# A change to a kernel

A Trainium2 kernel in raw Bass. Each change is traced through the code before it is run; then its result is given, and at the end why.

## The inputs

From the reference program:

~~~python
kernel_name = 'mk_seq_postln_d1_jaxref_r8_72d564'
_drawn_inputs = setup_inputs
def setup_inputs(seed: int=0):
    np.random.seed(seed)
    _w = jnp.asarray
    def _L0_attn_setup():
        import jax, jax.numpy as jnp
        import numpy as np
        EMBED_DIM = 256
        NUM_HEADS = 16
        HEAD_DIM = EMBED_DIM // NUM_HEADS
        BASE = 10000.0
        def rotate_half(x):
            half = x.shape[-1] // 2
            x1, x2 = (x[..., :half], x[..., half:])
            return jnp.concatenate([-x2, x1], axis=-1)
        def apply_rope(x, base=BASE):
            S, Dh = (x.shape[-2], x.shape[-1])
            inv_freq = 1.0 / base ** (jnp.arange(0, Dh, 2, dtype=jnp.float32) / Dh)
            t = jnp.arange(S, dtype=jnp.float32)
            freqs = jnp.einsum('i,j->ij', t, inv_freq)
            emb = jnp.concatenate([freqs, freqs], axis=-1)
            return x * jnp.cos(emb) + rotate_half(x) * jnp.sin(emb)
        key = jax.random.key(seed)
        ks = jax.random.split(key, 9)
        B, S, D = (2, 256, EMBED_DIM)
        xavier = lambda k, shape: jax.random.uniform(k, shape, jnp.float32, -1.0, 1.0) * float(np.sqrt(6.0 / (shape[0] + shape[1])))
        return {'x': jax.random.normal(ks[0], (B, S, D), jnp.float32), 'q_w': xavier(ks[1], (D, D)), 'k_w': xavier(ks[2], (D, D)), 'v_w': xavier(ks[3], (D, D)), 'q_b': jnp.zeros((D,), jnp.float32), 'k_b': jnp.zeros((D,), jnp.float32), 'v_b': jnp.zeros((D,), jnp.float32), 'out_w': xavier(ks[4], (D, D)), 'out_b': jnp.zeros((D,), jnp.float32)}
    _L0_attn_in = _L0_attn_setup()
    def _L0_ffn_setup():
        import jax, jax.numpy as jnp
        import numpy as np
        B, S, H, E, I, TOPK = (1, 128, 256, 16, 128, 2)
        SCALE = 1.0
        key = jax.random.key(seed)
        k0, k1, k2, k3 = jax.random.split(key, 4)
        hidden_states = jax.random.normal(k0, (B, S, H), dtype=jnp.float32)
        gate_w = jax.random.normal(k1, (E, H), dtype=jnp.float32) * 0.02
        gate_up_proj = jax.random.normal(k2, (E, H, 2 * I), dtype=jnp.float32) / np.sqrt(H)
        down_proj = jax.random.normal(k3, (E, I, H), dtype=jnp.float32) / np.sqrt(I)
        return {'hidden_states': hidden_states, 'gate_w': gate_w, 'gate_up_proj': gate_up_proj, 'down_proj': down_proj}
    _L0_ffn_in = _L0_ffn_setup()
    _d = {'L0_attn_x': _L0_attn_in['x'], 'L0_attn_q_w': _L0_attn_in['q_w'], 'L0_attn_k_w': _L0_attn_in['k_w'], 'L0_attn_v_w': _L0_attn_in['v_w'], 'L0_attn_q_b': _L0_attn_in['q_b'], 'L0_attn_k_b': _L0_attn_in['k_b'], 'L0_attn_v_b': _L0_attn_in['v_b'], 'L0_attn_out_w': _L0_attn_in['out_w'], 'L0_attn_out_b': _L0_attn_in['out_b'], 'L0_ffn_gate_w': _L0_ffn_in['gate_w'], 'L0_ffn_gate_up_proj': _L0_ffn_in['gate_up_proj'], 'L0_ffn_down_proj': _L0_ffn_in['down_proj']}
    _x0 = _d['L0_attn_x']
    _d['L0_attn_x'] = jax.random.normal(jax.random.fold_in(jax.random.key(seed), 1), (16, 256, 256), dtype=_x0.dtype)
    del _x0
    return _d
def setup_inputs(seed=0):
    import zlib
    import numpy as np
    out = dict(_drawn_inputs(seed))
    spreads = {'L0_attn_q_b': (0.0, 0.1),
     'L0_attn_k_b': (0.0, 0.1),
     'L0_attn_v_b': (0.0, 0.1),
     'L0_attn_out_b': (0.0, 0.1)}
    factors = {}
    for name, (base, spread) in spreads.items():
        noise = np.random.default_rng([zlib.crc32(name.encode()), seed]).standard_normal(out[name].shape)
        drawn = base * np.exp(spread * noise) if base else spread * noise
        out[name] = jnp.asarray(drawn.astype(out[name].dtype))
    for name, factor in factors.items():
        out[name] = (out[name] * factor).astype(out[name].dtype)
    return out
~~~

## The kernel

This version passes the check below. Parts that the changes do not touch are left out, as marked.

~~~python
from contextlib import ExitStack
import concourse.bass as bass
import numpy as np
from concourse import mybir
ALU = mybir.AluOpType
ACT = mybir.ActivationFunctionType
AX = mybir.AxisListType
F32 = mybir.dt.float32
BF16 = mybir.dt.bfloat16
F16 = mybir.dt.float16
I32 = mybir.dt.int32
P = 128
B, S, D = 16, 256, 256
H, DH = 16, 16
E, I, TOPK = 16, 128, 2
TOK = B * S
TILES = TOK // P
KC = D // P
ST = S // P
EPS = 1e-5
SCALE = float(DH) ** -0.5
NBLK = (TOK * TOPK + E * (P - 1)) // P
NBLK += NBLK % 2
# ... lines 24 to 29 stand in the diff
_at = 0
for _name, _n in (("ident", P), ("before", P), ("cos", ST * P), ("sin", ST * P), ("rev", E), ("full", TILES),
                  ("lower", E * E), ("iota", P), ("blocks", NBLK), ("token", TILES)):
    CONST[_name] = (_at, _at + _n)
    _at += _n
NCONST = _at
UNITS = [
    (0, "qk0", 0), (0, "pv0", 3), (0, "lg", 5), (0, "mt3", 3),
# ... lines 38 to 45 left out
NAMES = [u[1] for u in UNITS]
LAG = {u[1]: u[2] for u in UNITS}
BANK = {name: n % 2 for n, name in enumerate(NAMES)}
# ... lines 49 to 60 left out
def build(nc, x, xT, wqkT, wvT, woT, gateT, bqk, bv, bo, gup, down, const, out):
# ... lines 62 to 68 left out
    with ExitStack() as ctx:
        def sb(name, shape, dt=F32):
            return ctx.enter_context(nc.sbuf_tensor(name, shape, dt))
        def sem(name):
            return ctx.enter_context(nc.semaphore(name))
        cst = sb("cst", [P, NCONST])
        def c(name):
            a, b = CONST[name]
            return cst[:, a:b]
        ident16 = sb("ident16", [P, P], BF16)
        before16 = sb("before16", [P, P], BF16)
        ones16 = sb("ones16", [P, P], BF16)
        iota16 = sb("iota16", [P, P], F16)
        blocks16 = sb("blocks16", [P, NBLK], F16)
# ... lines 83 to 97 left out
        planes = sb("planes", [P, 2, ST, 3, 2 * D], BF16)
        planesT = sb("planesT", [P, 4, 3, S], BF16)
        stacks = sb("stacks", [P, 2, 2, 2, 8, S], BF16)
        V = sb("V", [P, 2, ST, H, 32])
# ... lines 102 to 107 left out
        attn = sb("attn", [P, ST, D])
        attnT = sb("attnT", [P, KC, S])
        y = sb("y", [P, ST, D])
# ... lines 111 to 113 left out
        rstd = sb("rstd", [P, ST])
        x1 = sb("x1", [P, 2, ST, D])
        x1T = sb("x1T", [P, KC, S])
        logits = sb("logits", [P, TILES, E])
        wgu = sb("wgu", [P, KC, E, 2 * I])
        late = stacks[:].rearrange("p a b c h t -> p (a b c h t)").bitcast(F32)
        wgu_flat = wgu[:].rearrange("p c e f -> p c (e f)")
# ... lines 121 to 133 stand in the diff
        w_top = sb("w_top", [P, 2, TILES])
        chosen16 = sb("chosen16", [P, TILES, E], BF16)
        counts = sb("counts", [P, 4, E])
        slot_f = sb("slot_f", [P, 2, TILES])
# ... lines 138 to 151 stand in the diff
        interT = sb("interT", [P, 2, P])
        yb = sb("yb", [P, 4, D])
        slot_cur = sb("slot_cur", [P, 2, TOPK, GT], I32)
        z = sb("z", [P, 2, GT, D])
        z_stats = sb("z_stats", [P, 2, GT, 6])
        z_moments = sb("z_moments", [P, 2, GT, 2])
        z_var = sb("z_var", [P, 2, GT])
        z_rs = sb("z_rs", [P, 2, GT])
        ps_score = ctx.enter_context(nc.psum_tensor("ps_score", [P, 2, 4, S], F32))
        ps_max = ctx.enter_context(nc.psum_tensor("ps_max", [P, 2, ST, S], F32))
        ps_unit = ctx.enter_context(nc.psum_tensor("ps_unit", [P, 2, 512], F32))
        s_const, s_wqk, s_w, s_experts = (sem("const_loaded"), sem("qk_weights_loaded"), sem("weights_loaded"),
                                          sem("experts_loaded"))
        s_setup, s_setup_pool = sem("setup_vector"), sem("setup_pool")
        s_xqk = [sem(f"xT_qk_loaded{u}") for u in range(2)]
        s_xv = [sem(f"xT_v_loaded{u}") for u in range(2)]
        s_xn = [sem(f"xn_loaded{u}") for u in range(2)]
        s_stack = [sem(f"stack_half_loaded{u}") for u in range(2)]
        s_mrows = [sem(f"max_rows_loaded{g}") for g in range(4)]
        s_x1_out = sem("x1_written")
        filled = {n: sem(f"filled_{n}") for n in NAMES}
        emptied = {n: sem(f"emptied_{n}") for n in NAMES}
        s_score, s_exp = sem("score_pair_filled"), sem("exp_pair_done")
        s_max, s_red = sem("max_head_filled"), sem("max_head_reduced")
        s_mhi, s_mpl = sem("max_high_plane"), sem("max_planes_done")
        s_rope = sem("rope_step")
        s_xb, s_inv = sem("x_with_bias"), sem("sums_inverted")
        s_stats, s_mom, s_ve, s_rstd, s_x1 = (sem("ln_stats"), sem("ln_moments"), sem("ln_var_eps"),
# ... lines 180 to 187 stand in the diff
        s_it, s_ite = sem("interT_filled"), sem("interT_emptied")
        s_y, s_ye = sem("block_y_filled"), sem("block_y_emptied")
        s_ys = [sem(f"block_y_written{u}") for u in range(4)]
        s_slc, s_yt = sem("slots_copied"), [[sem(f"y_gathered{u}_{n}") for n in range(GT)] for u in range(2)]
        s_x1b = [sem(f"x1_reloaded{u}") for u in range(2)]
        s_z, s_zs, s_zm, s_zv, s_zr, s_o = (sem("z_step"), sem("z_stats"), sem("z_moments"), sem("z_var_eps"),
                                            sem("z_rstd"), sem("out_done"))
        s_out = [sem(f"out_written{u}") for u in range(2)]
        def unit(name, dt=F32):
            bank = ps_unit[:, BANK[name], :]
            return bank if dt == F32 else bank.bitcast(dt)
        def wait_bank(pe, i, name):
            n = NAMES.index(name)
            for back in range(1, len(UNITS) * (MAXLAG + 2)):
# ... lines 202 to 204 left out
                if BANK[other] == BANK[name] and runs(turn, LAG[other]):
                    if isinstance(turn, int) and turn < 0:
                        return
                    pe.wait_ge(emptied[other], turn - LAG[other] + 1)
                    return
        def is_filled(engine, i, name):
            engine.wait_ge(filled[name], i - LAG[name] + 1)
        def was_emptied(engine, i, name):
# ... lines 213 to 218 stand in the diff
        X = AX.X
        block = ctx.enter_context(nc.Block())
        @block.sync
        def _(sp):
            sp.dma_start(xT_qk[:, 0], xT_c[:, :, 0:S]).then_inc(s_xqk[0], 16)
            sp.dma_start(wqk[:], wqkT.rearrange("(c p) n -> p c n", p=P)).then_inc(s_wqk, 16)
            sp.dma_start(bqk_sb[:], bqk).then_inc(s_wqk, 16)
            sp.dma_start(cst[:], const).then_inc(s_const, 16)
            for dst, src in ((wv[:], wvT.rearrange("(c p) n -> p c n", p=P)),
                             (wo[:], woT.rearrange("(c p) n -> p c n", p=P)),
                             (gw[:], gateT.rearrange("(c p) n -> p c n", p=P)), (bv_sb[:], bv), (bo_sb[:], bo)):
                sp.dma_start(dst, src).then_inc(s_w, 16)
            def stack_plane(b, u, hh, l):
                for j in range(3 - l):
                    at = STACK_AT[j] + l * DH
                    sp.dma_start(stacks[at:at + DH, u, 0, hh], planesT[:, hh, l, :]).then_inc(s_stack[hh], 16)
                for r in range(3 - l):
                    at = STACK_AT[l] + r * DH
                    sp.dma_start(stacks[at:at + DH, u, 1, hh], planesT[:, 2 + hh, l, :]).then_inc(s_stack[hh], 16)
            def body(i, u):
                if runs(i + 1, 0):
                    if not isinstance(i, int) or i >= 1:
                        sp.wait_ge(filled["qk1"], i)
                    sp.dma_start(xT_qk[:, 1 - u], xT_c[:, :, bass.ds((i + 1) * S, S)]).then_inc(s_xqk[1 - u], 16)
                if runs(i, 1):
                    if not isinstance(i, int) or i >= 3:
                        sp.wait_ge(filled["vv"], i - 2)
                    sp.dma_start(xT_v[:, 1 - u], xT_c[:, :, bass.ds((i - 1) * S, S)]).then_inc(s_xv[1 - u], 16)
                if runs(i, 3):
                    if not isinstance(i, int) or i >= 5:
                        sp.wait_ge(s_xb, i - 4)
                    sp.dma_start(xn[:, 1 - u], x_t[:, bass.ds((i - 3) * ST, ST), :]).then_inc(s_xn[1 - u], 16)
                if runs(i, 1):
                    for l in range(3):
                        was_emptied(sp, i, f"tp{l}")
                        if l == 0 and runs(i, 3):
                            sp.wait_ge(s_score, 8 * (i - 3) + 4)
                        stack_plane(i - 1, 1 - u, 0, l)
                    if runs(i, 3):
                        sp.wait_ge(s_score, 8 * (i - 3) + 8)
                    for l in range(3):
                        stack_plane(i - 1, 1 - u, 1, l)
                if runs(i, 4):
                    sp.wait_ge(s_x1, ST * (i - 4) + ST)
                    sp.dma_start(x1_t[:, bass.ds((i - 4) * ST, ST), :], x1[:, u]).then_inc(s_x1_out, 16)
                if isinstance(i, int) and i == 2:
                    for chunk in range(KC):
                        sp.dma_start(wgu[:, chunk], gup[:, chunk * P:(chunk + 1) * P, :].rearrange("e p f -> p e f")
                                     ).then_inc(s_experts, 16)
                if isinstance(i, int) and i == B + 2:
                    sp.wait_ge(s_score, 8 * B)
                    sp.dma_start(wdn, down.rearrange("e p h -> p e h")).then_inc(s_experts, 16)
            iterations(sp, body)
            with sp.Fori(0, NBLK // 4) as trip:
                for u in range(4):
                    b = 4 * trip + u
                    sp.wait_ge(s_ye, b + 1)
                    sp.dma_start(ys_t[:, bass.ds(b, 1), :], yb[:, u:u + 1, :]).then_inc(s_ys[u], 16)
            def reload(g, u):
                sp.dma_start(x1b[:, u], x1_t[:, bass.ds(GT * g, GT), :]).then_inc(s_x1b[u], 16)
# ... lines 279 to 285 stand in the diff
                for u in range(2):
                    g = 2 * trip + u
                    sp.wait_ge(s_z, 2 * GT * g + 2 * GT)
                    reload(g + 2, u)
                    store(g, u)
            store(GROUPS - 2, 0)
            for n in range(0, GT, 2):
                t = TILES - GT + n
                sp.wait_ge(s_o, t + 2)
                sp.dma_start(out_t[:, t:t + 2, :], o[:, 1, n:n + 2]).then_inc(s_out[1], 16)
            sp.wait_ge(s_out[0], 16 * GROUPS // 2)
            sp.wait_ge(s_out[1], 16 * (GROUPS // 2 - 1 + GT // 2))
        @block.gpsimd
        def _(pool):
# ... lines 300 to 305 left out
            def rope(i, u, t):
# ... lines 307 to 315 left out
                pool.wait_ge(emptied[f"qk{t}"], i + 1)
                pool.tensor_tensor(a4, q4, cos, ALU.mult).then_inc(s_rope, 1)
                for lo, other in ((0, h), (h, 0)):
                    pool.tensor_tensor(b4[:, :, lo:lo + h], q4[:, :, other:other + h],
                                       sin[:, lo:lo + h].unsqueeze(1).to_broadcast([P, 4, h]),
                                       ALU.mult).then_inc(s_rope, 1)
                pool.wait_ge(s_rope, n + 3)
                pool.tensor_tensor(rope_a[:], rope_a[:], rope_b[:], ALU.add).then_inc(s_rope, 1)
# ... lines 324 to 327 left out
                pool.tensor_scalar(planes[:, u, t, 0], rope_a[:], 1.0, 0.0, ALU.mult, ALU.add).then_inc(s_rope, 1)
                pool.wait_ge(s_rope, n + 5)
                pool.tensor_tensor(rope_b[:], rope_a[:], planes[:, u, t, 0], ALU.subtract).then_inc(s_rope, 1)
                pool.wait_ge(s_rope, n + 6)
                apart(pool)
                pool.tensor_scalar(planes[:, u, t, 1], rope_b[:], 1.0, 0.0, ALU.mult, ALU.add).then_inc(s_rope, 1)
                pool.wait_ge(s_rope, n + 7)
                pool.tensor_tensor(planes[:, u, t, 2], rope_b[:], planes[:, u, t, 1], ALU.subtract).then_inc(s_rope, 1)
            def body(i, u):
                if runs(i, 4):
                    b = i - 4
                    pool.wait_ge(s_xn[u], 8 * (b - u) + 16)
                    if not isinstance(i, int) or i >= 5:
                        pool.wait_ge(emptied["op"], b)
                    pool.tensor_tensor(xb[:], xn[:, u], bo_sb[:].unsqueeze(1).to_broadcast([P, ST, D]),
                                       ALU.add).then_inc(s_xb, 1)
                if runs(i, 0):
                    rope(i, u, 0)
                if runs(i, 4):
                    pool.wait_ge(s_mom, ST * b + ST)
                    apart(pool)
                    pool.tensor_scalar(vareps[:], moments[:, :, 1], 1.0, EPS, ALU.mult, ALU.add).then_inc(s_ve, 1)
                    pool.wait_ge(s_ve, b + 1)
                    pool.tensor_tensor(rstd[:], vareps[:], half_neg[:, 0:ST], ALU.pow).then_inc(s_rstd, 1)
# ... lines 352 to 358 stand in the diff
                    pool.wait_ge(s_idc, group + 1)
                if not first:
                    pool.wait_ge(s_xt, b - 7)
                apart(pool)
                pool.indirect_dma_start(out=xg[:, u, :], out_offset=None, in_=x1_dram,
                                        in_offset=bass.IndirectOffsetOnAxis(ap=id_cur[:, u:u + 1], axis=0)
# ... lines 365 to 367 left out
            with pool.Fori(0, NBLK // 8 - 1) as trip:
                for u in range(8):
                    gather(8 * trip + (8 + u), u, 2 * trip + (2 + u // 4), False)
            for u in range(4):
                pool.wait_ge(s_ys[u], 16 * NBLK // 4)
            def top(g, u, first):
                pool.wait_ge(s_slc, g + 1)
                for n in range(GT):
                    if not first:
                        pool.wait_ge(s_z, 2 * GT * (g - 2) + 4 * (n // 2) + 4)
# ... lines 378 to 382 left out
            def z_rstd(g, u):
                pool.wait_ge(s_zm, GT * g + GT)
                apart(pool)
                pool.tensor_scalar(z_var[:, u], z_moments[:, u, :, 1], 1.0, EPS, ALU.mult, ALU.add).then_inc(s_zv, 1)
# ... lines 387 to 398 left out
        def _(act):
            def empty(i, name, dst, src):
                is_filled(act, i, name)
                nc.scalar.copy(dst, src).then_inc(emptied[name], 1)
            def exp(b, pair, first):
                slot = pair % 4
                act.wait_ge(s_score, 8 * b + pair + 1)
                if pair >= 4:
                    act.wait_ge(filled[f"pv{(pair - 4) // 2}"], b + 1)
                elif not first:
# ... lines 409 to 414 stand in the diff
                        exp(i - lag, pair, isinstance(i, int) and i == lag)
                    for s, name, ulag in UNITS:
                        if s != step or not runs(i, ulag):
                            continue
                        if name[:2] == "pv":
                            g = int(name[2])
                            if not isinstance(i, int) or i >= 5:
                                act.wait_ge(filled["tr1"], i - 4)
                            empty(i, name, outT[:, 1 - u, g, :], unit(name)[:, 0:S])
                        elif name[:2] == "mt":
# ... lines 425 to 429 left out
                        elif name[:2] == "tp":
                            l = int(name[2])
                            if not isinstance(i, int) or i >= 2:
                                for half in s_stack:
                                    act.wait_ge(half, 16 * STACK_DMAS * (i - 1))
                            empty(i, name, planesT[:, :, l, :], unit(name, BF16).rearrange("p (c t) -> p c t", c=4))
                        elif name == "at":
# ... lines 437 to 446 stand in the diff
                act.wait_ge(s_xt, b + 1)
                if not isinstance(b, int) or b >= 2:
                    act.wait_ge(s_gu, b - 1)
                nc.scalar.copy(xgT[:, u].rearrange("p c t -> p (c t)"), ps_score[:, 0, 2 * u, :]).then_inc(s_xte, 1)
            def silu(b, u):
                act.wait_ge(s_gu, b + 1)
                if not isinstance(b, int) or b >= 2:
                    act.wait_ge(s_in, b - 1)
                nc.scalar.activation(sg[:, u, :], ps_score[:, 1, 2 * u, 0:P], ACT.Silu).then_inc(s_sg, 1)
            def blk(k, u8, trip8):
                full = not isinstance(k, int)
                if u8 % 4 == 0 and (full or k + 4 < NBLK) and (full or k > 0):
                    ids_copy(2 * trip8 + (u8 // 4 + 1), (u8 // 4 + 1) % 2)
                if full or k < NBLK:
                    xT_out(k, u8 % 2)
                if full or 0 <= k - 1 < NBLK:
# ... lines 463 to 467 left out
            with act.Fori(0, NBLK // 8 - 2) as trip:
                for u8 in range(8):
                    blk(8 * trip + (8 + u8), u8, trip + 1)
            for k in range(NBLK - 8, NBLK + 1):
                blk(k, k % 8, k // 8)
            def slots_copy(g, u, first):
# ... lines 474 to 479 stand in the diff
                for u in range(2):
                    slots_copy(2 * trip + (2 + u), u, False)
        @block.vector
        def _(dve):
            V_ = nc.vector
            V_.memset(ones16[:], 1.0).then_inc(s_setup, 1)
            pair = float(np.array([0x3F803F80], np.uint32).view(np.float32)[0])
# ... lines 487 to 490 left out
            V_.tensor_copy(before16[:], c("before")).then_inc(s_setup, 1)
            V_.tensor_copy(iota16[:], c("iota")).then_inc(s_setup, 1)
            V_.tensor_copy(blocks16[:], c("blocks")).then_inc(s_setup, 1)
# ... lines 494 to 496 left out
            def reduce_head(b, h):
                dve.wait_ge(s_max, 16 * b + h + 1)
                V_.tensor_reduce(negmax[:, :, h], ps_max[:, h % 2], X, ALU.max, negate=True).then_inc(s_red, 1)
# ... lines 500 to 505 left out
            def unit_out(i, u, name):
# ... lines 507 to 517 left out
                elif name[:2] == "tr":
# ... lines 519 to 522 left out
                    V_.tensor_tensor(attn[:, t].rearrange("p (h d) -> p h d", h=H), r[:, :, 0:DH],
                                     inv[:, t, :].unsqueeze(2).to_broadcast([P, H, DH]), ALU.mult).then_inc(emptied[name], 1)
                elif name == "op":
                    dve.wait_ge(s_xb, b + 1)
                    V_.tensor_tensor(y[:], unit(name).rearrange("p (t d) -> p t d", t=ST), xb[:],
                                     ALU.add).then_inc(emptied[name], 1)
# ... lines 529 to 535 left out
                elif name == "lg":
                    V_.tensor_copy(logits[:, bass.ds(b * ST, ST), :],
                                   unit(name)[:, 0:ST * E].rearrange("p (t e) -> p t e", t=ST)).then_inc(emptied[name], 1)
            def normalise(b, u, first):
# ... lines 540 to 543 left out
                for t in range(ST):
                    V_.tensor_scalar(x1[:, u, t, :], y[:, t, :], moments[:, t, 0:1], rstd[:, t:t + 1],
                                     ALU.subtract, ALU.mult).then_inc(s_x1, 1)
            def body(i, u):
                for step in range(8):
                    units = [name for s, name, lag in UNITS if s == step and runs(i, lag)]
                    for n in range(max(2, len(units))):
                        if n < 2 and runs(i, 2):
                            reduce_head(i - 2, 2 * step + n)
                            if n == 1 and step % 2:
                                max_planes(i - 2, step // 2)
                        if n < len(units) and units[n][:2] in ("qk", "vv", "tr", "op", "lg"):
# ... lines 556 to 630 stand in the diff
                    dve.wait_ge(s_it, b - 1)
                V_.tensor_tensor(inter[:, u, :], ps_score[:, 1, 2 * u, I:2 * I], sg[:, u, :], ALU.mult).then_inc(s_in, 1)
            def interT_out(b, u):
                dve.wait_ge(s_it, b + 1)
                if not isinstance(b, int) or b >= 2:
                    dve.wait_ge(s_y, b - 1)
                V_.tensor_copy(interT[:, u, :], ps_max[:, u, 0, 0:P]).then_inc(s_ite, 1)
            def y_out(b, u, u4):
                dve.wait_ge(s_y, b + 1)
                if not isinstance(b, int) or b >= 4:
                    dve.wait_ge(s_ys[u4], 4 * (b - u4))
                V_.tensor_copy(yb[:, u4, :], ps_unit[:, u, 0:D]).then_inc(s_ye, 1)
            def blk(k, u4):
                full = not isinstance(k, int)
# ... lines 645 to 700 left out
        def _(pe):
            T = nc.tensor
            ident = c("ident")
            def scores(b, pair, par, first):
# ... lines 705 to 708 left out
                for n in range(2):
                    head = 2 * pair + n
                    for kt in range(ST):
                        mm = T.matmul(ps_score[:, pair % 2, 2 * n + kt, :],
# ... lines 713 to 715 left out
            def max_scores(b, head, par, first):
# ... lines 717 to 720 left out
                for qt in range(ST):
                    mm = T.matmul(ps_max[:, head % 2, qt, :],
# ... lines 723 to 725 left out
            def fill(i, u, name):
                b, par = i - LAG[name], (u + LAG[name]) % 2
                wait_bank(pe, i, name)
                if name[:2] == "qk":
                    t = int(name[2])
                    pe.wait_ge(s_xqk[par], 8 * (b - par) + 16)
                    for k in range(KC):
                        mm = T.matmul(unit(name), xT_qk[:, par, k, t * P:(t + 1) * P], wqk[:, k, :],
                                      start=(k == 0), stop=(k == KC - 1))
                elif name == "vv":
                    pe.wait_ge(s_xv[par], 8 * (b - par) + 16)
                    for t in range(ST):
                        for k in range(KC):
                            mm = T.matmul(unit(name)[:, t * D:(t + 1) * D], xT_v[:, par, k, t * P:(t + 1) * P],
                                          wv[:, k, :], start=(k == 0), stop=(k == KC - 1))
                elif name[:2] == "tp":
# ... lines 742 to 744 left out
                    for t in range(ST):
                        for q in range(4):
                            mm = T.transpose(out4[:, q, t * P:(t + 1) * P], planes[:, par, t, l, q * P:(q + 1) * P],
                                             ident16[:])
                elif name[:2] == "mt":
                    g = int(name[2])
                    pe.wait_ge(s_mpl, 4 * b + g + 1)
                    for qt in range(ST):
                        mm = T.transpose(unit(name, BF16)[0:8, qt * P:(qt + 1) * P],
                                         mplanes[:, g, qt].rearrange("p l h -> p (l h)"), ident16[:])
                elif name[:2] == "pv":
# ... lines 756 to 758 left out
                    for kt in range(ST):
                        for n in range(4):
                            pair = 2 * g + n // 2
                            mm = T.matmul(unit(name)[32 * n:32 * n + 32, 0:S], V[:, par, kt, 4 * g + n, :],
                                          probs[:, pair % 4, 2 * (n % 2) + kt, :], start=(kt == 0), stop=(kt == ST - 1))
                elif name[:2] == "tr":
                    t = int(name[2])
                    was_emptied(pe, b + LAG["pv3"], "pv3")
                    for g in range(4):
                        mm = T.transpose(unit(name)[:, g * P:(g + 1) * P], outT[:, par, g, t * P:(t + 1) * P], ident)
                elif name in ("at", "xt"):
# ... lines 770 to 774 left out
                    for k in range(KC):
                        for t in range(ST):
                            mm = T.transpose(unit(name)[:, k * S + t * P:k * S + (t + 1) * P],
                                             src[:, t, k * P:(k + 1) * P], ident)
                elif name in ("op", "lg"):
                    before, lhs, w, n = ("at", attnT, wo, D) if name == "op" else ("xt", x1T, gw, E)
                    was_emptied(pe, b + LAG[before], before)
                    for t in range(ST):
                        for k in range(KC):
# ... lines 784 to 789 stand in the diff
                    pe.wait_ge(s_const, 16)
                    pe.wait_ge(s_setup, 6)
                    pe.wait_ge(s_setup_pool, 3)
                for step in range(8):
                    units = [name for s, name, lag in UNITS if s == step and runs(i, lag)]
                    lag, pair = (3, step + 2) if step < 6 else (2, step - 6)
                    if runs(i, lag):
                        scores(i - lag, pair, (u + lag) % 2, isinstance(i, int) and i == lag == 2)
                    for n in range(max(2, len(units))):
                        if n < 2 and runs(i, 2):
# ... lines 800 to 822 stand in the diff
                return pe.value_load(be_i[0:1, bass.ds(b, 1)], min_val=0, max_val=(E - 1) * D)
            def blk(k, u8):
                full = not isinstance(k, int)
                if full or 0 <= k - 3 < NBLK:
                    w_down = loaded[u8 - 3] if u8 >= 2 and (full or k < NBLK) else expert(k - 3)
                if full or 0 <= k - 1 < NBLK:
                    w_up = loaded[u8 - 1] = expert(k - 1)
                if full or k < NBLK:
# ... lines 831 to 834 left out
                    for n in range(KC):
                        mm = T.transpose(ps_score[:, 0, 2 * u, n * P:(n + 1) * P], xg[:, u8, n * P:(n + 1) * P], ident)
                    mm.then_inc(s_xt, 1)
                if full or 0 <= k - 1 < NBLK:
# ... lines 839 to 842 left out
                    for n in range(KC):
                        mm = T.matmul(ps_score[:, 1, 2 * u, :], xgT[:, u, n, :],
                                      wgu_flat[:, n, bass.ds(w_up, 2 * I)],
                                      start=(n == 0), stop=(n == KC - 1))
                    mm.then_inc(s_gu, 1)
                if full or 0 <= k - 2 < NBLK:
# ... lines 849 to 852 left out
                    T.transpose(ps_max[:, u, 0, 0:P], inter[:, u, :], ident).then_inc(s_it, 1)
# ... lines 854 to 868 left out
def constants():
    a = np.zeros((P, NCONST), np.float32)
    def put(name, v):
        lo, hi = CONST[name]
# ... lines 873 to 924 left out
~~~

## The check

Each version is built for the chip and then run in the instruction-level simulator with its race detector on. The run must end, and the outputs must be finite and agree with the reference within bounds. A version can fail by a data race, a semaphore race, a deadlock, NaN or inf, wrong values, a read of memory that it has not written, or a refusal by the build. The simulator fills memory that was never written with NaN and refuses most reads of bytes that still belong to an earlier tile.

## Change 1, to the kernel above

~~~diff
--- before.py
+++ after.py
@@ -24,6 +24,7 @@
 ID0 = TOK // 2
 GT = 4
 GROUPS = TILES // GT
+EARLY = 2 * (B - 2)
 QROWS = 6 * DH
 SROWS = QROWS + 2
 CONST = {}
@@ -121,13 +122,12 @@
         wdn_flat = late[:, 0:E * D]
         wdn = wdn_flat.rearrange("p (e h) -> p e h", e=E)
         y_top = late[:, E * D:2 * E * D].rearrange("p (u a k h) -> p u a k h", u=2, a=GT, k=TOPK)
+        planes_f = planes[:].rearrange("p u t l n -> p (u t l n)").bitcast(F32)
+        R = TILES * E
+        r_p, r_a, r_b, r_oh0, r_oh1, r_c = (planes_f[:, n * R:(n + 1) * R].rearrange("p (t e) -> p t e", e=E)
+                                            for n in range(6))
+        r_oh = (r_oh0, r_oh1)
         probs_f = probs[:].rearrange("p a b s -> p (a b s)")
-        R = TILES * E
-        r_p = probs_f[:, 0:R].rearrange("p (t e) -> p t e", e=E)
-        r_a = probs_f[:, R:2 * R].rearrange("p (t e) -> p t e", e=E)
-        r_b = probs_f[:, 2 * R:3 * R].rearrange("p (t e) -> p t e", e=E)
-        r_oh = [probs_f[:, (3 + k) * R:(4 + k) * R].rearrange("p (t e) -> p t e", e=E) for k in range(2)]
-        r_big = probs_f[:, 5 * R:5 * R + NBLK * E]
         x1b = probs_f[:, 0:2 * GT * D].rearrange("p (u a h) -> p u a h", u=2, a=GT)
         o = probs_f[:, 2 * GT * D:4 * GT * D].rearrange("p (u a h) -> p u a h", u=2, a=GT)
         col = sb("col", [P, 8, TILES])
@@ -138,14 +138,15 @@
         slot_i = sb("slot_i", [P, 2, TILES], I32)
         part_i = sb("part_i", [P, 2, 2, TILES], I32)
         part_f = sb("part_f", [P, 2, 2, TILES])
-        oh_in = sb("oh_in", [P, 4, P], F16)
-        oh_blk = sb("oh_blk", [P, 4, NBLK], F16)
+        base_f = sb("base_f", [P, 2, TILES])
+        oh_in = late[:, E * D:2 * E * D].bitcast(F16).rearrange("p (t k n) -> p t k n", t=TILES, k=TOPK)
+        oh_blk = sb("oh_blk", [P, TOPK, 8, NBLK], F16)
         ids_f = sb("ids_f", [P, NBLK])
         ids_i = sb("ids_i", [P, NBLK], I32)
         be_f = sb("be_f", [1, NBLK])
         be_i = sb("be_i", [1, NBLK], I32)
         id_cur = sb("id_cur", [P, 8], I32)
-        xg = planes[:].rearrange("p u t l n -> p (u t l n)").bitcast(F32)[:, 0:8 * D].rearrange("p (a h) -> p a h", a=8)
+        xg = probs_f[:, 2 * GT * D:2 * GT * D + 8 * D].rearrange("p (a h) -> p a h", a=8)
         xgT = sb("xgT", [P, 2, KC, P])
         sg = sb("sg", [P, 2, I])
         inter = sb("inter", [P, 2, I])
@@ -180,8 +181,10 @@
                                              sem("ln_rstd"), sem("x1_done"))
         s_rexp, s_r = sem("router_exp"), sem("router_step")
         s_pos = sem("positions_filled")
-        s_oh, s_ohu = sem("one_hots_done"), sem("one_hots_used")
-        s_route = sem("routing_done")
+        s_chosen, s_place = sem("experts_chosen"), sem("places_known")
+        s_ohin, s_blocks = sem("place_one_hots_done"), sem("blocks_known")
+        s_oh, s_ohu = [sem(f"block_one_hots_done{k}") for k in range(TOPK)], sem("one_hots_used")
+        s_ids, s_be, s_slots = sem("ids_ready"), sem("block_experts_ready"), sem("slots_ready")
         s_idc, s_xg = sem("block_ids_copied"), [sem(f"rows_gathered{u}") for u in range(8)]
         s_xt, s_xte = sem("block_xT_filled"), sem("block_xT_emptied")
         s_gu, s_sg, s_in = sem("gate_up_filled"), sem("gate_silu_done"), sem("inter_done")
@@ -213,6 +216,15 @@
             engine.wait_ge(emptied[name], i - LAG[name] + 1)
         def apart(engine):
             engine.nop(nofuse=True)
+        def block_one_hot(engine, ops, t, k):
+            if t >= 8:
+                engine.wait_ge(s_ohu, TOPK * (t - 8) + k + 1)
+            apart(engine)
+            ops.tensor_scalar(oh_blk[:, k, t % 8], blocks16[:], part_f[:, 0, k, t:t + 1],
+                              c("token")[:, t:t + 1], ALU.is_equal, ALU.mult).then_inc(s_oh[k], 1)
+        def position_of(lo, hi):
+            bank = (ps_max[:, 0] if lo < EARLY else ps_score[:, 0, 0:2]).rearrange("p t s -> p (t s)")
+            return bank[:, 0:TILES * E].rearrange("p (t e) -> p t e", e=E)[:, lo:hi]
         N_W_DMA = 5
         STACK_DMAS = 12
         STACK_AT = (0, 3 * DH, 5 * DH)
@@ -279,7 +291,7 @@
             def store(g, u):
                 sp.wait_ge(s_o, GT * g + GT)
                 sp.dma_start(out_t[:, bass.ds(GT * g, GT), :], o[:, u]).then_inc(s_out[u], 16)
-            sp.wait_ge(s_route, 3)
+            sp.wait_ge(s_be, 1)
             for g in range(2):
                 reload(g, g)
             with sp.Fori(0, GROUPS // 2 - 1) as trip:
@@ -352,7 +364,17 @@
                 if runs(i, 0):
                     rope(i, u, 1)
             iterations(pool, body)
-            pool.wait_ge(s_route, 3)
+            pool.wait_ge(s_score, 8 * B)
+            for part, (lo, hi) in enumerate(((0, EARLY), (EARLY, TILES))):
+                pool.wait_ge(s_place, part + 1)
+                for t in range(lo, hi):
+                    for k in range(TOPK):
+                        apart(pool)
+                        pool.tensor_scalar(oh_in[:, t, k], iota16[:], part_f[:, 1, k, t:t + 1], None,
+                                           ALU.is_equal).then_inc(s_ohin, 1)
+            pool.wait_ge(s_blocks, 1)
+            for t in range(TILES):
+                block_one_hot(pool, pool, t, 1)
             pool.wait_ge(s_x1_out, 16 * B)
             def gather(b, u, group, first):
                 if u % 4 == 0:
@@ -409,6 +431,8 @@
                     act.wait_ge(filled[f"pv{(pair + 4) // 2}"], b)
                 nc.scalar.activation(probs[:, slot], ps_score[:, pair % 2], ACT.Exp, scale=SCALE).then_inc(s_exp, 1)
             def body(i, u):
+                if isinstance(i, int) and i == B + 2:
+                    router_exp(0, EARLY)
                 for step in range(8):
                     lag, pair = (3, step + 2) if step < 6 else (2, step - 6)
                     if runs(i, lag):
@@ -437,10 +461,12 @@
                             empty(i, name, attnT[:], unit(name).rearrange("p (c t) -> p c t", c=KC))
                         elif name == "xt":
                             empty(i, name, x1T[:], unit(name).rearrange("p (c t) -> p c t", c=KC))
+            def router_exp(lo, hi):
+                act.wait_ge(emptied["lg"], hi // ST)
+                nc.scalar.activation(r_p[:, lo:hi], logits[:, lo:hi], ACT.Exp, scale=-1.0).then_inc(s_rexp, 1)
             iterations(act, body)
-            act.wait_ge(emptied["lg"], B)
-            nc.scalar.activation(r_p, logits[:], ACT.Exp, scale=-1.0).then_inc(s_rexp, 1)
-            act.wait_ge(s_route, 3)
+            router_exp(EARLY, TILES)
+            act.wait_ge(s_ids, 1)
             def ids_copy(g, h):
                 nc.scalar.copy(id_cur[:, 4 * h:4 * h + 4], ids_i[:, bass.ds(4 * g, 4)]).then_inc(s_idc, 1)
             def xT_out(b, u):
@@ -474,6 +500,7 @@
                 if not first:
                     act.wait_ge(s_z, 2 * GT * (g - 1))
                 nc.scalar.copy(slot_cur[:, u], slot_i[:, :, bass.ds(GT * g, GT)]).then_inc(s_slc, 1)
+            act.wait_ge(s_slots, 1)
             slots_copy(0, 0, True)
             slots_copy(1, 1, True)
             with act.Fori(0, GROUPS // 2 - 1) as trip:
@@ -556,75 +583,108 @@
                             unit_out(i, u, units[n])
                     if step == 5 and runs(i, 4):
                         normalise(i - 4, u, isinstance(i, int) and i < 6)
+                    if isinstance(i, int):
+                        early_routing(i, step)
+            step_no = [0]
+            def done(ins):
+                step_no[0] += 1
+                ins.then_inc(s_r, 1)
+                dve.wait_ge(s_r, step_no[0])
+            def row(n, lo, hi):
+                return col[:, n, lo:hi]
+            def over_e(a, n):
+                return a.unsqueeze(2).to_broadcast([P, n, E])
+            def router_probs(lo, hi):
+                dve.wait_ge(s_rexp, 1 if lo == 0 else 2)
+                done(V_.tensor_scalar(r_a[:, lo:hi], r_p[:, lo:hi], 1.0, None, ALU.add))
+                done(V_.reciprocal(r_b[:, lo:hi], r_a[:, lo:hi]))
+                done(V_.reduce_sum(row(0, lo, hi), r_b[:, lo:hi], X))
+                done(V_.reciprocal(row(1, lo, hi), row(0, lo, hi)))
+                done(V_.tensor_tensor(r_p[:, lo:hi], r_b[:, lo:hi], over_e(row(1, lo, hi), hi - lo), ALU.mult))
+            def choose(lo, hi, k):
+                rev = c("rev").unsqueeze(1).to_broadcast([P, hi - lo, E])
+                done(V_.tensor_reduce(row(2 + k, lo, hi), r_p[:, lo:hi], X, ALU.max))
+                done(V_.tensor_tensor(r_a[:, lo:hi], r_p[:, lo:hi], over_e(row(2 + k, lo, hi), hi - lo), ALU.is_equal))
+                done(V_.tensor_tensor(r_b[:, lo:hi], r_a[:, lo:hi], rev, ALU.mult))
+                done(V_.tensor_reduce(row(4, lo, hi), r_b[:, lo:hi], X, ALU.max))
+                done(V_.tensor_tensor(r_oh[k][:, lo:hi], rev, over_e(row(4, lo, hi), hi - lo), ALU.is_equal))
+                if k == 0:
+                    done(V_.scalar_tensor_tensor(out=r_p[:, lo:hi], in0=r_oh[0][:, lo:hi], scalar=-4.0,
+                                                 in1=r_p[:, lo:hi], op0=ALU.mult, op1=ALU.add))
+                else:
+                    V_.tensor_tensor(chosen16[:, lo:hi], r_oh[0][:, lo:hi], r_oh[1][:, lo:hi], ALU.add).then_inc(s_chosen, 1)
+            def places(lo, hi):
+                n = hi - lo
+                dve.wait_ge(s_pos, 1 if lo == 0 else 3)
+                pos = position_of(lo, hi)
+                V_.tensor_tensor(r_a[:, lo:hi], pos, r_oh[0][:, lo:hi], ALU.mult).then_inc(s_r, 1)
+                V_.tensor_tensor(r_b[:, lo:hi], pos, r_oh[1][:, lo:hi], ALU.mult).then_inc(s_r, 1)
+                step_no[0] += 2
+                dve.wait_ge(s_r, step_no[0])
+                V_.reduce_sum(slot_f[:, 0, lo:hi], r_a[:, lo:hi], X).then_inc(s_r, 1)
+                V_.reduce_sum(slot_f[:, 1, lo:hi], r_b[:, lo:hi], X).then_inc(s_r, 1)
+                step_no[0] += 2
+                dve.wait_ge(s_r, step_no[0])
+                done(V_.tensor_copy(slot_i[:, :, lo:hi], slot_f[:, :, lo:hi]))
+                V_.tensor_scalar(part_i[:, 0, :, lo:hi], slot_i[:, :, lo:hi], 7, None, ALU.arith_shift_right).then_inc(s_r, 1)
+                V_.tensor_scalar(part_i[:, 1, :, lo:hi], slot_i[:, :, lo:hi], P - 1, None, ALU.bitwise_and).then_inc(s_r, 1)
+                step_no[0] += 2
+                dve.wait_ge(s_r, step_no[0])
+                V_.tensor_copy(part_f[:, 1, :, lo:hi], part_i[:, 1, :, lo:hi]).then_inc(s_place, 1)
+                done(V_.tensor_copy(part_f[:, 0, :, lo:hi], part_i[:, 0, :, lo:hi]))
+            def early_routing(i, step):
+                if (i, step) == (B + 2, 1):
+                    router_probs(0, EARLY)
+                elif (i, step) == (B + 2, 3):
+                    choose(0, EARLY, 0)
+                elif (i, step) == (B + 2, 5):
+                    choose(0, EARLY, 1)
+                elif (i, step) == (B + 3, 5):
+                    places(0, EARLY)
             iterations(dve, body)
-            step = [0]
-            def done(ins):
-                step[0] += 1
-                ins.then_inc(s_r, 1)
-                dve.wait_ge(s_r, step[0])
-            def row(n):
-                return col[:, n, :]
-            def over_e(a):
-                return a.unsqueeze(2).to_broadcast([P, TILES, E])
-            rev = c("rev").unsqueeze(1).to_broadcast([P, TILES, E])
-            dve.wait_ge(s_rexp, 1)
-            done(V_.tensor_scalar(r_a, r_p, 1.0, None, ALU.add))
-            done(V_.reciprocal(r_b, r_a))
-            done(V_.reduce_sum(row(0), r_b, X))
-            done(V_.reciprocal(row(1), row(0)))
-            done(V_.tensor_tensor(r_p, r_b, over_e(row(1)), ALU.mult))
-            for k in range(TOPK):
-                done(V_.tensor_reduce(row(2 + k), r_p, X, ALU.max))
-                done(V_.tensor_tensor(r_a, r_p, over_e(row(2 + k)), ALU.is_equal))
-                done(V_.tensor_tensor(r_b, r_a, rev, ALU.mult))
-                done(V_.tensor_reduce(row(4), r_b, X, ALU.max))
-                done(V_.tensor_tensor(r_oh[k], rev, over_e(row(4)), ALU.is_equal))
-                if k == 0:
-                    done(V_.scalar_tensor_tensor(out=r_p, in0=r_oh[0], scalar=-4.0, in1=r_p, op0=ALU.mult, op1=ALU.add))
-            V_.tensor_tensor(chosen16[:], r_oh[0], r_oh[1], ALU.add).then_inc(s_route, 1)
-            done(V_.tensor_tensor(row(5), row(2), row(3), ALU.add))
-            done(V_.reciprocal(row(6), row(5)))
-            for k in range(TOPK):
-                done(V_.tensor_tensor(w_top[:, k, :], row(2 + k), row(6), ALU.mult))
+            router_probs(EARLY, TILES)
+            choose(EARLY, TILES, 0)
+            choose(EARLY, TILES, 1)
             dve.wait_ge(s_pos, 2)
-            cmp = r_big[:, 0:E * TILES].rearrange("p (e j) -> p e j", e=E)
+            cmp = r_c.rearrange("p t e -> p (t e)").rearrange("p (e j) -> p e j", e=E)
             done(V_.tensor_copy(counts[:, 3, :], ps_max[:, 1, 0, 0:E]))
             done(V_.tensor_tensor(cmp, counts[:, 3, :].unsqueeze(2).to_broadcast([P, E, TILES]),
                                   c("full").unsqueeze(1).to_broadcast([P, E, TILES]), ALU.is_gt))
+            places(EARLY, TILES)
             done(V_.reduce_sum(counts[:, 0, :], cmp, X))
-            low = r_big[:, 0:E * E].rearrange("p (e f) -> p e f", e=E)
+            low = r_c[:, 0:E]
             done(V_.tensor_tensor(low, counts[:, 0, :].unsqueeze(1).to_broadcast([P, E, E]),
                                   c("lower").rearrange("p (e f) -> p e f", e=E), ALU.mult))
             done(V_.reduce_sum(counts[:, 1, :], low, X))
+            before = counts[:, 1, :].unsqueeze(1).to_broadcast([P, TILES, E])
+            V_.tensor_tensor(r_a, before, r_oh[0], ALU.mult).then_inc(s_r, 1)
+            V_.tensor_tensor(r_b, before, r_oh[1], ALU.mult).then_inc(s_r, 1)
+            step_no[0] += 2
+            dve.wait_ge(s_r, step_no[0])
+            V_.reduce_sum(base_f[:, 0, :], r_a, X).then_inc(s_r, 1)
+            V_.reduce_sum(base_f[:, 1, :], r_b, X).then_inc(s_r, 1)
+            step_no[0] += 2
+            dve.wait_ge(s_r, step_no[0])
+            V_.tensor_tensor(part_f[:, 0], part_f[:, 0], base_f[:], ALU.add).then_inc(s_blocks, 1)
+            dve.wait_ge(s_blocks, 1)
+            for t in range(TILES):
+                block_one_hot(dve, V_, t, 0)
             done(V_.tensor_tensor(counts[:, 2, :], counts[:, 0, :], counts[:, 1, :], ALU.add))
-            done(V_.scalar_tensor_tensor(out=r_a, in0=counts[:, 1, :].unsqueeze(1).to_broadcast([P, TILES, E]),
-                                         scalar=float(P), in1=ps_max[:, 0].rearrange("p t s -> p (t s)").rearrange("p (t e) -> p t e", e=E),
-                                         op0=ALU.mult, op1=ALU.add))
-            for k in range(TOPK):
-                done(V_.tensor_tensor(r_b, r_a, r_oh[k], ALU.mult))
-                done(V_.reduce_sum(slot_f[:, k, :], r_b, X))
-            done(V_.tensor_copy(slot_i[:], slot_f[:]))
-            done(V_.tensor_scalar(part_i[:, 0], slot_i[:], 7, None, ALU.arith_shift_right))
-            done(V_.tensor_scalar(part_i[:, 1], slot_i[:], P - 1, None, ALU.bitwise_and))
-            done(V_.tensor_copy(part_f[:], part_i[:]))
-            ends = r_big[0:1, 0:NBLK * E].rearrange("p (b e) -> p b e", e=E)
+            dve.wait_ge(s_ohu, TILES * TOPK)
+            done(V_.tensor_scalar(ids_f[:], ps_unit[:, 0, 0:NBLK], float(ID0), None, ALU.add))
+            V_.tensor_copy(ids_i[:], ids_f[:]).then_inc(s_ids, 1)
+            ends = probs_f[0:1, 0:NBLK * E].rearrange("p (b e) -> p b e", e=E)
             done(V_.tensor_tensor(ends, c("blocks")[0:1].unsqueeze(2).to_broadcast([1, NBLK, E]),
                                   counts[0:1, 2, :].unsqueeze(1).to_broadcast([1, NBLK, E]), ALU.is_ge))
             done(V_.reduce_sum(be_f[:], ends, X))
-            V_.tensor_scalar(be_i[:], be_f[:], float(E - 1), float(D), ALU.min, ALU.mult).then_inc(s_route, 1)
-            n = 0
-            for t in range(TILES):
-                for k in range(TOPK):
-                    if n >= 4:
-                        dve.wait_ge(s_ohu, n - 3)
-                    V_.tensor_scalar(oh_in[:, n % 4], iota16[:], part_f[:, 1, k, t:t + 1], None,
-                                     ALU.is_equal).then_inc(s_oh, 1)
-                    V_.tensor_scalar(oh_blk[:, n % 4], blocks16[:], part_f[:, 0, k, t:t + 1],
-                                     c("token")[:, t:t + 1], ALU.is_equal, ALU.mult).then_inc(s_oh, 1)
-                    n += 1
-            dve.wait_ge(s_ohu, TILES * TOPK)
-            done(V_.tensor_scalar(ids_f[:], ps_unit[:, 0, 0:NBLK], float(ID0), None, ALU.add))
-            V_.tensor_copy(ids_i[:], ids_f[:]).then_inc(s_route, 1)
+            V_.tensor_scalar(be_i[:], be_f[:], float(E - 1), float(D), ALU.min, ALU.mult).then_inc(s_be, 1)
+            done(V_.scalar_tensor_tensor(out=slot_f[:], in0=base_f[:], scalar=float(P), in1=slot_f[:],
+                                         op0=ALU.mult, op1=ALU.add))
+            V_.tensor_copy(slot_i[:], slot_f[:]).then_inc(s_slots, 1)
+            done(V_.tensor_tensor(col[:, 5], col[:, 2], col[:, 3], ALU.add))
+            done(V_.reciprocal(col[:, 6], col[:, 5]))
+            for k in range(TOPK):
+                done(V_.tensor_tensor(w_top[:, k, :], col[:, 2 + k], col[:, 6], ALU.mult))
             def gated(b, u):
                 dve.wait_ge(s_sg, b + 1)
                 if not isinstance(b, int) or b >= 2:
@@ -784,6 +844,28 @@
                             mm = T.matmul(unit(name)[:, t * n:(t + 1) * n], lhs[:, k, t * P:(t + 1) * P], w[:, k, :],
                                           start=(k == 0), stop=(k == KC - 1))
                 mm.then_inc(filled[name], 1)
+            count = ps_max[:, 1, 0, 0:E]
+            def position(lhs, t, lo, hi, start, stop):
+                return T.matmul(position_of(lo, hi), lhs,
+                                chosen16[:, t:t + 1, :].to_broadcast([P, hi - lo, E]), start=start, stop=stop)
+            def early_positions():
+                pe.wait_ge(s_chosen, 1)
+                T.matmul(position_of(0, EARLY), before16[:], chosen16[:, 0:EARLY], start=True, stop=False)
+                for t in range(EARLY - 1):
+                    mm = position(ones16[:], t, t + 1, EARLY, False, t == EARLY - 2)
+                mm.then_inc(s_pos, 1)
+                for t in range(EARLY):
+                    position(ones16[:], t, EARLY, TILES, t == 0, False)
+                    T.matmul(count, ones16[:], chosen16[:, t, :], start=(t == 0), stop=False)
+            def later_positions():
+                pe.wait_ge(s_chosen, 2)
+                for t in range(EARLY, TILES):
+                    mm = T.matmul(count, ones16[:], chosen16[:, t, :], start=False, stop=(t == TILES - 1))
+                mm.then_inc(s_pos, 1)
+                for t in range(EARLY, TILES - 1):
+                    position(ones16[:], t, t + 1, TILES, False, False)
+                T.matmul(position_of(EARLY, TILES), before16[:], chosen16[:, EARLY:],
+                         start=False, stop=True).then_inc(s_pos, 1)
             def body(i, u):
                 if isinstance(i, int) and i == 1:
                     pe.wait_ge(s_w, 16 * N_W_DMA)
@@ -800,23 +882,19 @@
                             max_scores(i - 2, 2 * step + n, u, isinstance(i, int) and i == 2 and step == 0)
                         if n < len(units):
                             fill(i, u, units[n])
+                    if isinstance(i, int) and (i, step) == (B + 3, 3):
+                        early_positions()
             pe.wait_ge(s_wqk, 32)
             iterations(pe, body)
-            pe.wait_ge(s_route, 1)
-            pos = ps_max[:, 0].rearrange("p t s -> p (t s)")
-            T.matmul(pos, before16[:], chosen16[:].rearrange("p t e -> p (t e)"), start=True, stop=False)
-            for t in range(TILES - 1):
-                after = TILES - 1 - t
-                mm = T.matmul(pos[:, (t + 1) * E:].rearrange("p (t e) -> p t e", e=E), ones16[:],
-                              chosen16[:, t:t + 1, :].to_broadcast([P, after, E]), start=False, stop=(after == 1))
-            mm.then_inc(s_pos, 1)
+            later_positions()
             for t in range(TILES):
-                mm = T.matmul(ps_max[:, 1, 0, 0:E], ones16[:], chosen16[:, t, :], start=(t == 0), stop=(t == TILES - 1))
-            mm.then_inc(s_pos, 1)
-            for n in range(TILES * TOPK):
-                pe.wait_ge(s_oh, 2 * n + 2)
-                T.matmul(ps_unit[:, 0, 0:NBLK], oh_in[:, n % 4], oh_blk[:, n % 4], start=(n == 0),
-                         stop=(n == TILES * TOPK - 1)).then_inc(s_ohu, 1)
+                for k in range(TOPK):
+                    n = TOPK * t + k
+                    pe.wait_ge(s_ohin, n + 1)
+                    pe.wait_ge(s_oh[k], t + 1)
+                    T.matmul(ps_unit[:, 0, 0:NBLK], oh_in[:, t, k], oh_blk[:, k, t % 8], start=(n == 0),
+                             stop=(n == TILES * TOPK - 1)).then_inc(s_ohu, 1)
+            pe.wait_ge(s_be, 1)
             pe.wait_ge(s_experts, 16 * (KC + 1))
             loaded = {}
             def expert(b):
~~~

### Trace

1. Hunks in order.
- `EARLY = 2 * (B - 2)` is 28 tiles.
- Router scratch `r_p..r_c` moves from `probs_f` to `planes_f` (6 slices of R).
- `oh_in` becomes an F16 view of `late[:, E*D:2*E*D]`; `oh_blk` is [P,2,8,NBLK]; `base_f` is new; `xg` moves to `probs_f[2048:4096]`.
- `s_route` splits into `s_chosen`, `s_place`, `s_ohin`, `s_blocks`, `s_oh[k]`, `s_ids`, `s_be`, `s_slots`.
- Helpers `block_one_hot` and `position_of` (banks `ps_max[:,0]` and `ps_score[:,0,0:2]`).
- SP reload waits `s_be`.
- Pool makes `oh_in` and the k=1 block one-hots.
- ACT runs `router_exp` twice and waits `s_ids`, `s_slots`.
- DVE routes tiles 0..27 inside iterations 18 and 19, the rest after.
- PE runs `early_positions` at (19, step 3), then `later_positions`, then the id matmuls, then waits `s_be`.

2. Sizes. TILES=32, R=512; `planes` holds 2·2·3·512=6144 BF16, or 3072 F32, exactly 6R. `late` is 8192 F32; its upper 4096 are 8192 F16 = 32·2·128, so `oh_in` fits. `probs` is 4·4·256=4096 F32, so `xg` ends at 4096. NBLK is 10224//128=79, then 80; `ends` takes 1280. `cmp` is 16·32=512, one R. New SBUF is 2560+256 bytes against 1024+640 removed, about 1.1 KiB more: small.

3. Does ACT deadlock at iteration 18? `router_exp(0, EARLY)` waits `emptied["lg"] >= 14`. With lag 5 that is batch 13, emptied by DVE in step 0 of iteration 18. On PE, step 0 issues `scores(15, 2)`, `pv0`, then `lg`. Scores pair 2 reuses `ps_score[:,0]` after exp of pair 0, which ACT issued in iteration 17 step 6. `pv0` uses pairs 0 and 1, also from ACT's iteration 17. `lg` has index 2, bank 0; `qk0` does not run at 18, so its bank predecessor is from iteration 17. `pv0` sits in bank 1 and need not be emptied first. `lg` also needs `xt` emptied. The line placing `xt` is left out, but `lg` is at step 0 behind `pv0`, and `xt` is not among the units printed before it in that turn, so it belongs to iteration 17. Only `mt3`, after `lg`, needs ACT to pass `pv0`. The wait is met, and DVE's `s_rexp` wait at step 1 follows.

4. Is `planes` dead when ACT writes `r_p`? The last rope is iteration 15; PE transposes batch 15's planes by iteration 16, before `lg` of batch 13 in PE's own order, and the Trainium skill states that matmuls complete in program order. PE `lg`, then DVE, then ACT closes it.

5. Does early PE work overwrite live PSUM? `early_positions` waits `s_chosen >= 1`, raised by DVE at (18, 5), after the last `reduce_head` (iteration 17), so `ps_max` is free. `ps_score[:,0]` was last read by exp of pair 6, batch 15, at (18, 4). `pv3` consumes that probability tile; `outT[:, 1 - u, g, :]` gives every `pv` an odd lag and `pv0` has lag 3, so it is likely in iteration 18. Its own waits are left out; the data need puts it behind `s_exp`. Iteration 19 issues no scores or maxima.

6. Accumulation flags, since a start clears a whole bank. Bank `ps_max[:,0]`: `before16` starts over 448 columns; t=0..26 add to tiles t+1..27, with stop at 26. Bank `ps_score[:,0,0:2]`: columns 448..511 start at t=0, add through t=27; later t=28, 29, 30 add to tiles 29.., 30.., 31, and `before16` adds to 28..31. Count lives in `ps_max[:,1]`, starts at t=0, continues 28..31. The three are in three banks, so no start clears another's bits. For t+1 ≤ 27 `position_of` picks `ps_max`, for t+1 ≥ 29 `ps_score`: consistent. `s_pos` goes 1 (early), 2 (count), 3 (late); DVE waits 1, 2, 3 at those points. DVE reads `ps_max[:,0]` while PE writes the other two banks: no bank shared.

7. Could DVE and PE wait on each other at iteration 19? DVE reaches `places(0, EARLY)` at the end of step 5; PE gives `s_pos` 1 at the end of step 3 and needs `s_chosen` 1 from iteration 18. Closed.

8. Does `oh_in` trample stacks? The upper half is u=1, batch 15's half, so this is live. Pool waits `s_score >= 8 * B` = 128, all pairs of batch 15; maxima of batch 15 came earlier on PE. `wdn` takes the lower half only. `y_top` reuses the upper half after all `s_ys`, far behind the id matmuls.

9. One-hot ring by hand. For t=8, k=1 the wait is 2·0+1+1=2: matmul n=1, which read slot 0 of k=1, is done. For t=31, k=0: 2·23+1=47, matmul n=46 (t=23, slot 7). PE n=0 needs `s_ohin` 1 and `s_oh[0]` 1; n=63 needs 64 and `s_oh[1]` 32. Pool's `oh_in` precedes its block one-hots and waits for `s_score` 128 and `s_place` 1, 2; the block one-hots then wait for `s_blocks` 1; none of these needs the id matmuls. No cycle; each semaphore has one incrementing engine.

10. Who writes Pool's new operands? `iota16` and `blocks16` are written by DVE before its iterations; `s_place` comes from DVE long afterward, and PE's wait on `s_setup` 6 feeds `s_score`. `part_f[:,1]` precedes `s_place`; `part_f[:,0]` with base precedes `s_blocks`. While Pool reads `part_f[:,1,k,t<28]`, DVE writes columns 28..31 or the other plane: disjoint. Scalars are both F32, all operands SBUF, so Pool touches no PSUM. The Trainium skill does not say whether Pool's tensor-scalar takes `is_equal`; no printed rule refuses it.

11. Values. Old block was (128·base + pos)>>7; new is (pos>>7) + base, the same, and pos & 127 is unchanged. `slot_f` later adds 128·base before `s_slots`. `low` overwrites `cmp` only after `reduce_sum(counts[:, 0, :], cmp, X)` under `done`. Every same-engine dependent read has a wait, including the two-instruction pairs advancing `step_no` by 2.

12. Moved readers. `ends` overlaps `x1b`; SP reload waits `s_be`, after `ends` is reduced, and x1 in DRAM is reached through `s_ye`, behind Pool's `s_x1_out` wait. `xg` overlaps probability slots 2 and 3 and `o`: gathers follow `s_idc`, hence `s_ids`, hence PE's last id matmul after all `pv`; `o` comes after all blocks. PE waits `s_be` before `value_load` and before reusing `ps_score`, `ps_max`, `ps_unit`, whose DVE reads all precede `s_be`. ACT's `slot_i` read waits `s_slots`.

13. No fault was found. The riskiest new access is Pool writing `oh_in` over batch 15's stacks half, closed by `pool.wait_ge(s_score, 8 * B)`; next is ACT's early wait, closed by the unit order of step 0. Residual doubt lies in the left-out unit list and Pool's `is_equal`. The forecast is that the version will pass.

Verdict before the run: it passes the check (chance of passing: 82 in 100).

### Result

The version passed the check.

## Why change 1 passed

A near version failed with a data race:

~~~text
PsumBankConflict: PSUM bank conflict (core 0): DVE READ(ps_max) and the earlier PE WRITE(ps_max) both use PSUM bank 4, partitions 0-31, and nothing orders them: the earlier instruction is PE instruction #2611 and engine DVE is only synchronized with PE instructions through #2580.
Prior Instruction I-6988 :  PE Matmult out=[dt.float32@ps_max_set+448:[[1024, 128], [1, 64]]] in=[dt.bfloat16@chosen16_set+240:[[512, 128], [0, 4], [1, 16]], dt.bfloat16@ones16_set:[[128, 128], [1, 128]]] start_tensor_calc=False stop_tensor_calc=False tile_size=(128, 128) tile_position=(0, 0) 
[cut]
~~~

From that version to this one:

~~~diff
--- before.py
+++ after.py
@@ -223,4 +223,7 @@
             ops.tensor_scalar(oh_blk[:, k, t % 8], blocks16[:], part_f[:, 0, k, t:t + 1],
                               c("token")[:, t:t + 1], ALU.is_equal, ALU.mult).then_inc(s_oh[k], 1)
+        def position_of(lo, hi):
+            bank = (ps_max[:, 0] if lo < EARLY else ps_score[:, 0, 0:2]).rearrange("p t s -> p (t s)")
+            return bank[:, 0:TILES * E].rearrange("p (t e) -> p t e", e=E)[:, lo:hi]
         N_W_DMA = 5
         STACK_DMAS = 12
@@ -614,5 +617,5 @@
                 n = hi - lo
                 dve.wait_ge(s_pos, 1 if lo == 0 else 3)
-                pos = ps_max[:, 0].rearrange("p t s -> p (t s)").rearrange("p (t e) -> p t e", e=E)[:, lo:hi]
+                pos = position_of(lo, hi)
                 V_.tensor_tensor(r_a[:, lo:hi], pos, r_oh[0][:, lo:hi], ALU.mult).then_inc(s_r, 1)
                 V_.tensor_tensor(r_b[:, lo:hi], pos, r_oh[1][:, lo:hi], ALU.mult).then_inc(s_r, 1)
@@ -842,13 +845,11 @@
                                           start=(k == 0), stop=(k == KC - 1))
                 mm.then_inc(filled[name], 1)
-            pos = ps_max[:, 0].rearrange("p t s -> p (t s)")
             count = ps_max[:, 1, 0, 0:E]
             def position(lhs, t, lo, hi, start, stop):
-                return T.matmul(pos[:, lo * E:hi * E].rearrange("p (t e) -> p t e", e=E), lhs,
+                return T.matmul(position_of(lo, hi), lhs,
                                 chosen16[:, t:t + 1, :].to_broadcast([P, hi - lo, E]), start=start, stop=stop)
             def early_positions():
                 pe.wait_ge(s_chosen, 1)
-                T.matmul(pos[:, 0:EARLY * E], before16[:], chosen16[:, 0:EARLY].rearrange("p t e -> p (t e)"),
-                         start=True, stop=False)
+                T.matmul(position_of(0, EARLY), before16[:], chosen16[:, 0:EARLY], start=True, stop=False)
                 for t in range(EARLY - 1):
                     mm = position(ones16[:], t, t + 1, EARLY, False, t == EARLY - 2)
@@ -864,5 +865,5 @@
                 for t in range(EARLY, TILES - 1):
                     position(ones16[:], t, t + 1, TILES, False, False)
-                T.matmul(pos[:, EARLY * E:], before16[:], chosen16[:, EARLY:].rearrange("p t e -> p (t e)"),
+                T.matmul(position_of(EARLY, TILES), before16[:], chosen16[:, EARLY:],
                          start=False, stop=True).then_inc(s_pos, 1)
             def body(i, u):
~~~

The easiest place to break is `places(0, EARLY)`. DVE reads the early positions after `dve.wait_ge(s_pos, 1 if lo == 0 else 3)`, while PE, having raised `s_pos` to 1, carries straight on in `early_positions` with the contributions to tiles 28 to 31. No semaphore holds PE back for that read.

What keeps it right is `bank = (ps_max[:, 0] if lo < EARLY else ps_score[:, 0, 0:2])`. PE's continuing writes go to the `ps_score` bank and to `count` in `ps_max[:, 1]`, while DVE reads `ps_max[:, 0]`.

The near version kept all positions in `ps_max[:, 0]`. Its message names a PE write at `ps_max_set+448` of 64 columns with `chosen16_set+240`: 448 is 28·16 and 240 is 15·16, so this is `position(ones16[:], 15, EARLY, TILES, ...)`. DVE was synchronised through #2580. Two matmuls per tile after that put t=15 at #2611, the instruction named. The DVE instruction is not printed; likely it is one of the two products reading `pos` in `places(0, EARLY)`.

The columns are disjoint, yet bank and partitions are shared. The message states the rule, and the Trainium skill's PSUM page agrees: order accesses by bank and quadrant, not by address.

On a chip. No chip run of this version is shown, and a pass in the simulator leaves that open.

The trace in hindsight. The forecast was right. Step 6 decided it: positions and count sit in three banks, and "DVE reads `ps_max[:,0]` while PE writes the other two banks" is the very separation that the near version lacked. No step that the forecast rests on is found false; step 1 is loose in listing `s_ohin` and `s_oh[k]` under `s_route`, since the diff makes them from the old `s_oh`. The sizes in step 2 and the ring counts in step 9 (2, 47, 64, 32) recount correctly.

Step 3 inferred the place of `xt` from left-out units, and step 5 inferred the order of `pv3` from left-out waits. The pass leaves no deadlock or race there in the simulator. It also settles step 10's doubt for this builder and simulator: Pool's `is_equal` was accepted. The trace named no fault.

To carry over. When a change lets TensorE go on accumulating after it has signalled a partial result to VectorE, check that the later matmuls write a different PSUM bank from the one being read. Disjoint columns of one bank on the same partitions are not enough.
